# A change to a kernel

A Trainium2 kernel in raw Bass. Each change is traced through the code before it is run; then its result is given, and at the end why.

## The inputs

From the reference program:

~~~python
kernel_name = 'mk_vit_tower_cls_d1_tok_img768_r4_6a9a7d'
~~~

The reference program's inputs, by name, type and shape:

~~~text
x: float32 [32, 3, 84, 84]
cls_tok: float32 [1, 1, 192]
L0_tok_W: float32 [192, 3, 16, 16]
L0_tok_b: float32 [192]
L0_attn_W_attn: float32 [192, 576]
L0_attn_b_attn: float32 [576]
L0_attn_W_proj: float32 [192, 192]
L0_attn_b_proj: float32 [192]
L0_ffn_norm1_w: float32 [192]
L0_ffn_w_qkv: float32 [192, 1152]
L0_ffn_w_out: float32 [768, 192]
L0_ffn_norm2_w: float32 [192]
L0_ffn_w_router: float32 [192, 16]
L0_ffn_w_gate_up: float32 [16, 192, 768]
L0_ffn_w_down: float32 [16, 384, 192]
~~~

## The kernel

This version passes the check below. Parts that the changes do not touch are left out, as marked.

~~~python
from contextlib import ExitStack
import numpy as np
import concourse.bass as bass
from concourse import mybir
F32 = mybir.dt.float32
I32 = mybir.dt.int32
U32 = mybir.dt.uint32
ALU = mybir.AluOpType
ACT = mybir.ActivationFunctionType
AX = mybir.AxisListType
IMAGES, CH, SIDE, PATCH = 32, 3, 84, 16
GRID = SIDE // PATCH
S = GRID * GRID + 1
D = 192
# ... lines 15 to 18 left out
GT = 2
GROUPS = TILES // GT
# ... lines 21 to 38 left out
RT = TILES // 2
# ... lines 40 to 58 left out
for _name, _w in (("bcls", D), ("wpatch", PK * D), ("wqkv1", 2 * 3 * D), ("wproj", 2 * D), ("small", 16),
                  ("bprow", D), ("wqk2", 2 * 5 * 2 * C), ("wv2", 2 * D), ("wout", 6 * D), ("wr", 2 * E),
                  ("w2row", D)):
# ... lines 62 to 68 left out
def build_tower(nc, xp, fw, cst, wgu, wdn, moe_in, resid, parts, out):
    ctx = ExitStack()
    with ctx:
# ... lines 72 to 87 left out
        routed = sb("rows_to_route", [128, 2 * GT * 128])
# ... lines 89 to 91 left out
        rs = [sb("rstd_a", [128, 2 * GT]), sb("rstd_b", [128, GT])]
# ... lines 93 to 97 left out
        banks = ctx.enter_context(nc.psum_tensor("banks", [128, 8, 512], F32))
        ps = [banks[:, i, :] for i in range(8)]
# ... lines 100 to 114 left out
        w2row = fview("w2row")
# ... lines 116 to 129 left out
        def of_group(g, s):
# ... lines 131 to 133 left out
            w.hB, w.zB, w.u = hand[g % 2]
# ... lines 135 to 181 left out
        B = [stage_b(g, 1, probs2[:, :], by_key[:, :], attended2[:, :]) for g in range(GROUPS - 1)]
        B += [stage_b(3, 0, None, front[:, _F["wpatch"][0]:_F["small"][0]], xt_flat)]
# ... lines 184 to 222 left out
        ranks = sb("ranks_first_half", [128, RT * E])
# ... lines 224 to 272 left out
        rs_ready = [sem(f"rs_ready_{n}") for n in range(4)]
# ... lines 274 to 281 left out
        sub_ready = [sem("sub_ready_a"), sem("sub_ready_b")]
# ... lines 283 to 290 left out
        u_ready = [sem("u_ready_a"), sem("u_ready_b")]
        ut_done, ut_ready = sem("ut_done"), sem("ut_ready")
        v2_done, v2_ready = sem("v2_done"), sem("v2_ready")
# ... lines 294 to 300 left out
        wo_done, x2_ready = sem("wo_done"), sem("x2_ready")
# ... lines 302 to 306 left out
        ohs_ready, ranks_done, ranks_read = sem("ohs_ready"), sem("ranks_done"), sem("ranks_read")
# ... lines 308 to 374 left out
        def _(sp):
# ... lines 376 to 396 left out
            def tokens_to_dram(g):
                sp.wait_ge(u_ready[1], g * GT + GT)
                for i in range(IPT):
                    sp.dma_start(real_rows[i][:, g * GT:g * GT + GT, :],
                                 B[g].u[32 * i:32 * i + S, :, :]).then_inc(tokens_out[g % 2], 16)
            for g in range(GROUPS):
# ... lines 403 to 407 left out
                if g == 1:
                    load_front("wqk2", "w2row", rest_w_in)
# ... lines 410 to 455 left out
        def _(pool):
# ... lines 457 to 462 left out
            def rstd(g, n):
                s, cols = ((0, GT), (0, 2 * GT), None, (1, GT))[n]
                pool.wait_ge(ve_ready[n], g + 1)
                pool.tensor_tensor(rs[s][:, 0:cols], ve[s][:, 0:cols], const("neghalf")[:, 0:cols], ALU.pow)\
                    .then_inc(rs_ready[n], 1)
# ... lines 468 to 470 left out
            def a2(g):
# ... lines 472 to 475 left out
                pool.tensor_tensor(w.h, w.h, bprow.unsqueeze(1).to_broadcast([128, GT, D]), ALU.add).then_inc(hb_ready, 1)
            def a3(g):
                if g == 1:
                    pool.memset(B[0].p2[:, :, :, :, S:32], 0.0)
                    pool.wait_ge(patch_done, 4)
                    pool.memset(B[0].ot2, 0.0).then_inc(pads_set, 1)
            def a4(g):
                if g == 3:
                    pool.wait_ge(patch_done, TILES)
                    pool.memset(B[3].ot2, 0.0)
# ... lines 486 to 488 left out
            def b1(g):
                w = B[g]
                if B[g].s == 0:
                    pool.wait_ge(z_ready[1], GROUPS)
                    pool.memset(B[g].p2[:, :, :, :, S:32], 0.0).then_inc(pads_set, 1)
            def b2(g):
                w = B[g]
                for n in range(5):
                    if n == 1 and g < 2:
                        a1(g + 2)
                    pool.wait_ge(rope_mul, g * 5 + (n + 1))
                    to = w.kr if n == 0 else w.qr[:, :, :, n - 1, :]
                    pool.tensor_tensor(to, w.tmp[:, n % 2, :, 0], w.tmp[:, n % 2, :, 1], ALU.add).then_inc(rope_add, 1)
            def b6(g):
                w = B[g]
                rstd(g, 3)
                pool.wait_ge(x2_ready, g * 2 + 2)
                pool.tensor_tensor(hsum[:, bass.ds(g * GT, GT), :], w.hB, w.zB, ALU.add).then_inc(hsum_ready, 1)
            def payload_gates(q):
                pool.wait_ge(gates_set, TOPK * (q + 1))
                pool.tensor_tensor(pay_gates[:, q],
                                   oh[:, q].rearrange("p k t e -> p (k t) e").unsqueeze(2).to_broadcast([128, KT, 2, E]),
                                   gate[:, q].rearrange("p k t -> p (k t)").unsqueeze(2).unsqueeze(3)
                                   .to_broadcast([128, KT, 2, E]), ALU.mult).then_inc(pay_gates_set, 1)
            def payload_rows(q):
                pool.wait_ge(ohs_ready, q + 1)
                pool.tensor_tensor(pay_rows[:, q],
                                   oh[:, q].rearrange("p k t e -> p (k t) e").unsqueeze(2).to_broadcast([128, KT, 2, E]),
                                   rows_const[:, q].unsqueeze(3).to_broadcast([128, KT, 2, E]), ALU.mult)\
                    .then_inc(pay_rows_set, 1)
            lead([a1, a2, a3, a4, nothing, nothing, nothing, a8])
            for g in range(2):
                b2(g)
# ... lines 522 to 524 left out
                b6(g)
                a8(g + 2)
            b2(2)
            b1(3)
            b2(3)
# ... lines 530 to 532 left out
            b6(2)
            b6(3)
# ... lines 535 to 577 left out
        def _(act):
# ... lines 579 to 587 left out
            def mask_rows(w):
                act.activation(w.qr_all[C:C + S, 0].rearrange("p i r q -> p (i r) q"),
                               eye[C:C + S, C:C + S].unsqueeze(1).to_broadcast([S, GI * R, S]), ACT.Copy)
                act.activation(w.kbd2_all[C:C + S, 0].rearrange("p i g k -> p (i g) k"),
                               mask1[C:C + S].unsqueeze(1).to_broadcast([S, GI * G, S]), ACT.Copy).then_inc(mask_b, 1)
# ... lines 593 to 620 left out
            def a4(g):
                w = A[g]
                act.wait_ge(sub_ready[0], g + 1)
                act.activation(w.s3, w.s3, ACT.Exp, scale=HD1 ** -0.5).then_inc(exp_ready[0], 1)
                if g == 0:
                    copy_values(A[1], (2, 3))
            def a5(g):
                w = A[g]
                act.wait_ge(pt_done, g * 2 + 1)
                act.activation(w.pT[:, 0:512], w.ps[3][:, :], ACT.Copy).then_inc(pt_ready, 1)
                act.wait_ge(pt_done, g * 2 + 2)
                act.activation(w.pT[:, 512:768], w.ps[0][:, 0:256], ACT.Copy).then_inc(pt_ready, 1)
            def a7(g):
                w = A[g]
                act.wait_ge(ot_done, g + 1)
                for c in range(2):
                    act.activation(w.fTa[:, 256 * c:256 * c + 256], w.ps[2][0:C, 256 * c:256 * c + 256], ACT.Identity,
                                   bias=small[:, 4 + c:5 + c]).then_inc(ot_ready, 1)
            def b1(g):
                w = B[g]
                act.wait_ge(ut_done, g + 1)
# ... lines 642 to 648 stand in the diff
                act.wait_ge(v2_done, g + 1)
                act.activation(w.v2.rearrange("p t n -> p (t n)"), w.ps[1][:, 0:GT * D], ACT.Copy).then_inc(v2_ready, 1)
            def b3(g):
                w = B[g]
                act.wait_ge(sub_ready[1], g + 1)
                act.activation(w.sc[0:104, :], w.sc[0:104, :], ACT.Exp, scale=HD2 ** -0.5).then_inc(exp_ready[1], 1)
                if g < 2:
                    copy_values(A[g + 2], (2, 3))
            def b4(g):
                w = B[g]
                act.wait_ge(pads_set, 1 if B[g].s else 2)
                act.wait_ge(pt2_done, g * 2 + 1)
                act.activation(w.pT2[:, 0:2 * GT * R * S], w.ps[2][:, 0:2 * GT * R * S], ACT.Copy).then_inc(pbd_a, 1)
            def b5(g):
                w = B[g]
                act.wait_ge(pv2_done, g + 1)
                act.activation(w.ot2_by_image[:, 0:2], w.by_image[:, 0:2], ACT.Copy).then_inc(ot2_a, 1)
            def b6(g):
                w = B[g]
                for t in range(GT):
                    act.wait_ge(x2_ready, g * 2 + (t + 1))
                    act.activation(w.u[:, t, :], w.zB[:, t, :], ACT.Square,
                                   accum_out=ms[:, t:t + 1]).then_inc(sq_ready, 1)
            def b7(g):
                w = B[g]
# ... lines 674 to 678 left out
            def copy_ranks():
                act.wait_ge(ranks_done, 1)
                act.activation(ranks[:, :], ps[5][:, RANKS:RANKS + RT * E], ACT.Copy).then_inc(ranks_read, 1)
# ... lines 682 to 690 left out
            def keys(g):
                w = B[g]
                act.wait_ge(rope_add, g * 5 + 1)
                for n in range(G):
                    last = act.activation(w.kbd2[:, :, :, n, :], w.kr, ACT.Identity,
                                          scale=const("group_of_row", C)[:, n:n + 1])
                last.then_inc(kbd2_ready, 1)
            a2(0)
            for phase in (a3, a4, a5, a7):
                phase(0)
                phase(1)
            b1(0)
            for g in range(2):
                b2(g)
                keys(g)
                a2(g + 2)
                a3(g + 2)
                b3(g)
                b4(g)
                a4(g + 2)
                b5(g)
                a5(g + 2)
                b6(g)
                b1(g + 1)
# ... lines 715 to 733 stand in the diff
            gate_exp(1)
            copy_table(0)
            copy_table(1)
            def copy_x(j):
                act.wait_ge(xtr_done, j + 1)
                act.activation(xT.rearrange("p (c n) -> p c n", c=2)[:, :, rows_of(j)],
                               ps[6][:, 0:256].rearrange("p (c n) -> p c n", c=2)[:, :, rows_of(j)],
                               ACT.Copy).then_inc(xT_ready, 1)
            def silu(j):
                for c in range(NF):
                    act.wait_ge(gate_done, j * NF + (c + 1))
                    act.activation(sg[:, 128 * c:128 * c + TILE], gate_banks[c][:, 0:TILE], ACT.Silu).then_inc(sg_ready, 1)
            def silu_wide(j):
                act.wait_ge(gate_done, parts_of(j + 1))
                act.activation(sg, ps[0][:, 0:FF], ACT.Silu).then_inc(sg_ready, 1)
            def copy_h(j):
                act.wait_ge(htr_done, j - E + 1)
                act.activation(hT[j % 2], ps[4][:, 0:FF], ACT.Copy).then_inc(hT_ready, 1)
            copy_x(0)
            for j in range(E):
# ... lines 754 to 779 left out
        def _(dve):
            def layer_stats(g, n, src, ready, meanwhile=nothing):
# ... lines 782 to 789 left out
                last = dve.tensor_scalar(ve[0][:, 0:GT], mom[:, :, 1], LN_EPS, None, ALU.add)
                if n:
                    last = dve.tensor_scalar(ve[0][:, GT:2 * GT], mom[:, :, 1], 1.0 + RMS_EPS, RMS_EPS * LN_EPS,
                                             ALU.mult, ALU.add)
                last.then_inc(ve_ready[n], 1)
                meanwhile(g - 2)
                dve.wait_ge(rs_ready[n], g + 1)
            def normalise(src, to, first, ready):
                for t in range(GT):
                    last = dve.tensor_scalar(to[:, t, :], src[:, t, :], mom[:, t, 0:1], rs[0][:, first + t:first + t + 1],
                                             ALU.subtract, ALU.mult)
# ... lines 801 to 809 left out
            def less_max(g, n, w, rows):
# ... lines 811 to 815 left out
                last.then_inc(sub_ready[n], 1)
            def softmax(g, n, w, rows):
                row_max(g, n, w, rows)
                less_max(g, n, w, rows)
            def row_sums(g, n, w, rows):
                s3 = w.s3
                dve.wait_ge(exp_ready[n], g + 1)
                dve.tensor_reduce(sm[w.s][0:rows, :], s3, AX.X, ALU.add).then_inc(sum_ready[n], 1)
# ... lines 824 to 828 left out
            dve.tensor_tensor(base[:, :], ps[6][:, 0:D], const("pos"), ALU.add).then_inc(base_ready, 1)
            dve.wait_ge(base_ready, 1)
            def embed(g):
# ... lines 832 to 834 left out
                dve.tensor_tensor(w.h, bank[:, 0:GT * D].rearrange("p (t n) -> p t n", t=GT),
                                  base[:, :].unsqueeze(1).to_broadcast([128, GT, D]), ALU.add).then_inc(h_ready, 1)
# ... lines 837 to 844 left out
            def a3(g):
# ... lines 846 to 848 left out
                for c in range(2):
                    dve.wait_ge(k_ready, g * 2 + (c + 1))
                    last = dve.tensor_tensor(
                        w.kbd[:, c], w.k1[:, c].unsqueeze(2).to_broadcast([C, GI, HC, S]),
                        const("head_of_row", C).unsqueeze(1).unsqueeze(3).to_broadcast([C, GI, HC, S]), ALU.mult)
                last.then_inc(kbd_ready, 1)
            def a4(g):
                w = A[g]
                softmax(g, 0, w, 128)
# ... lines 858 to 862 left out
            def a6(g):
                w = A[g]
                dve.wait_ge(o_done, g + 1)
                dve.tensor_tensor(w.o1.rearrange("p t (h d) -> p (t h) d", h=H1),
                                  w.ps[1][:, 0:GT * D].rearrange("p (h d) -> p h d", d=HD1),
                                  rc[w.s][:, :].unsqueeze(2).to_broadcast([128, NR, HD1]), ALU.mult).then_inc(o_ready, 1)
            def a8(g):
                w = A[g]
                if g >= 2:
                    dve.wait_ge(hsum_ready, g - 1)
                dve.wait_ge(hb_ready, g + 1)
                dve.wait_ge(proj_done, g + 1)
                dve.tensor_tensor(w.hB, w.ps[3][:, 0:GT * D].rearrange("p (t n) -> p t n", t=GT), w.h,
                                  ALU.add).then_inc(h1_ready, 1)
                layer_stats(g, 1, w.hB, h1_ready, b8 if g >= 2 else nothing)
                if g >= 2:
                    dve.wait_ge(tokens_out[g % 2], 16 * IPT)
                    dve.wait_ge(mt_done, g - 1)
                normalise(w.hB, w.u, GT, u_ready[0])
                normalise(w.hB, w.zB, 0, z_ready[1])
            def b2(g):
                w = B[g]
# ... lines 885 to 890 stand in the diff
                    eo = w.ps[(2, 3, 0)[n % 3]][0:C, 0:2 * CT].rearrange("p (e i q) -> p e i q", e=2, i=GI)
                    turn = const("turn", C).rearrange("p (m e q) -> p m e q", m=2, e=2)
                    for m in range(2):
                        last = dve.tensor_tensor(w.tmp[:, n % 2, m], eo,
                                                 turn[:, m].unsqueeze(2).to_broadcast([C, 2, GI, S]), ALU.mult)
                    last.then_inc(rope_mul, 1)
            def b3(g):
                softmax(g, 1, B[g], 104)
                row_max(g + 2, 0, A[g + 2], 128)
                weigh(g)
                less_max(g + 2, 0, A[g + 2], 128)
            def weigh(g):
                w = B[g]
                row_sums(g, 1, w, 104)
                dve.wait_ge(pads_set, 1 if B[g].s else 2)
                for t in range(GT):
                    last = dve.tensor_tensor(
                        w.p2[:, t, :, :, 0:S],
                        w.sc[0:104, t * 12 * S:(t + 1) * 12 * S].rearrange("p (i g k) -> p g i k", i=IPT, g=G),
                        rc[w.s][0:104, 12 * t:12 * t + 12].rearrange("p (i g) -> p g i", i=IPT).unsqueeze(3)
                        .to_broadcast([104, G, IPT, S]), ALU.mult)
                last.then_inc(p2_ready, 1)
            def b4(g):
                w = B[g]
                if g == 0:
                    embed(3)
                dve.wait_ge(pt2_done, g * 2 + 2)
                dve.tensor_copy(w.pT2[:, 2 * GT * R * S:], w.ps[3][:, 0:GT * R * S]).then_inc(pbd_d, 1)
            def b5(g):
# ... lines 920 to 938 stand in the diff
                dve.tensor_copy(lg[:, bass.ds(g * (GT * E), GT * E)], w.ps[2][:, 0:GT * E]).then_inc(lg_ready, 1)
            done = [0]
            def then(ins):
                done[0] += 1
                ins.then_inc(r_dve, 1)
                dve.wait_ge(r_dve, done[0])
            def choose(q):
                ts = range(RT * q, RT * q + RT)
                tiles = slice(RT * q, RT * q + RT)
                dve.wait_ge(lg_ready, (q + 1) * RT // GT)
                for t in ts:
                    last = dve.max(top[:, t, :], lg[:, t * E:(t + 1) * E])
                then(last)
                dve.tensor_tensor(gap[:, :], top[:, tiles, 1], top[:, tiles, 0], ALU.subtract).then_inc(gap_ready, 1)
                for t in ts:
                    last = dve.max_index(topi[:, t, :], top[:, t, :], lg[:, t * E:(t + 1) * E])
                then(last)
                then(dve.tensor_scalar(topf[:, :, :], topi[:, tiles, 0:TOPK].rearrange("p t k -> p k t"),
                                       const("unrouted"), None, ALU.add))
                then(dve.tensor_tensor(oh[:, q].rearrange("p k t e -> p (k t) e"),
# ... lines 959 to 963 left out
                dve.tensor_tensor(ohs[:, q, 0:RT], oh[:, q, 0], oh[:, q, 1], ALU.add).then_inc(ohs_ready, 1)
                if q == 0:
                    dve.wait_ge(ohs_ready, 1)
                    dve.tensor_reduce(first_sum[:, :], ohs[:, 0, 0:RT].rearrange("p t e -> p e t"), AX.X, ALU.add)\
                        .then_inc(sum_set, 1)
            def place(q):
                dve.wait_ge(eg_ready, q + 1)
                then(dve.tensor_scalar(den[:, :], eg[:, :], 1.0, None, ALU.add))
                dve.reciprocal(gate[:, q, 0], den[:, :]).then_inc(gates_set, 1)
                dve.wait_ge(gates_set, TOPK * q + 1)
                dve.tensor_tensor(gate[:, q, 1], eg[:, :], gate[:, q, 0], ALU.mult).then_inc(gates_set, 1)
                if q == 0:
                    dve.wait_ge(ranks_read, 1)
                else:
                    dve.wait_ge(ranks_done, 2)
                rank = ranks[:, :] if q == 0 else ps[5][:, RANKS:RANKS + RT * E]
                then(dve.tensor_tensor(pick[:, :, :], oh[:, q].rearrange("p k t e -> p k (t e)"),
                                       rank.unsqueeze(1).to_broadcast([128, TOPK, RT * E]), ALU.mult))
                then(dve.tensor_reduce(slot[:, q], pick[:, :, :].rearrange("p k (t e) -> p (k t) e", e=E), AX.X, ALU.add))
                for k in range(TOPK):
                    dve.tensor_tensor(spot[:, q, k, :, 0:TILE], ramp[:, 0:TILE].unsqueeze(1).to_broadcast([128, RT, TILE]),
                                      slot[:, q, k * RT:k * RT + RT].unsqueeze(2).to_broadcast([128, RT, TILE]),
                                      ALU.is_equal).then_inc(spot_ready, 1)
            lead([a1, nothing, a3, a4, a5, a6, nothing, a8])
            for g in range(2):
                b2(g)
                a3(g + 2)
                b3(g)
                b4(g)
                b5(g)
                a5(g + 2)
                b6(g)
                a8(g + 2)
# ... lines 997 to 1012 stand in the diff
            choose(1)
            place(1)
            dve.tensor_copy(cnt[:, :], ps[5][:, RANKS + RT * E:]).then_inc(cnt_ready, 1)
            fixed = slice(0, TILE)
            dve.wait_ge(fold_done, 1)
            dve.tensor_scalar(ent_rows[fixed, 0, 0:E], ps[3][fixed, 0:E], float(TOKENS), None, ALU.add).then_inc(rows_in, 1)
            then(dve.scalar_tensor_tensor(apart[fixed, 0:E], ps[3][fixed, 0:E], 0.0, const("apart")[fixed, 0:E],
                                          ALU.is_ge, ALU.mult))
            dve.scalar_tensor_tensor(ent_rows[fixed, 1, 0:E], ps[3][fixed, E:2 * E], float(TOPK * TOKENS),
                                     apart[fixed, 0:E], ALU.add, ALU.add).then_inc(rows_in, 1)
            dve.wait_ge(fold_done, 2)
            dve.tensor_copy(ent_gates[fixed, 0:E], ps[4][fixed, 0:E]).then_inc(gates_in, 1)
            dve.wait_ge(cnt_ready, 1)
            then(dve.tensor_tensor(over_step, cnt[:, :].unsqueeze(2).to_broadcast([128, E, LEVELS]),
                                   const("levels").unsqueeze(1).to_broadcast([128, E, LEVELS]), ALU.is_gt))
            then(dve.tensor_reduce(etl[:, :], over_step, AX.X, ALU.add))
            then(dve.tensor_tensor(lessed, etl[:, :].unsqueeze(1).to_broadcast([128, E, E]),
                                   const("less").rearrange("p (a b) -> p a b", a=E), ALU.mult))
            then(dve.tensor_reduce(est[:, :], lessed, AX.X, ALU.add))
            dve.tensor_scalar(first_at[:, :], est[:, :], float(QUARTER), float(128 - TILE), ALU.mult, ALU.add)
            then(dve.tensor_tensor(een[:, :], est[:, :], etl[:, :], ALU.add))
            flat_slot = slot[:, :, :].rearrange("p q a -> p (q a)")
            def over_lists():
                then(dve.tensor_scalar(parts_used[:, :], ramp[0:1, 0:LISTED], float(SHARED), een[0:1, E - 1:E],
                                       ALU.mult, ALU.is_lt))
                then(dve.tensor_reduce(ef[:, 2 * NL:], parts_used[:, :], AX.X, ALU.add))
                dve.tensor_scalar(ef[:, 2 * NL:], ef[:, 2 * NL:], float(E), None, ALU.add)
# ... lines 1040 to 1042 left out
                then(dve.tensor_reduce(e0, le, AX.X, ALU.add))
                then(dve.tensor_scalar(e0, e0, float(E - 1), None, ALU.min))
                then(dve.tensor_scalar(e1, e0, -1.0, float(E - 1), ALU.mult, ALU.add))
                dve.tensor_copy(ei[:, :], ef[:, :]).then_inc(eid_ready, 1)
            def over_tiles():
                then(dve.tensor_tensor(chosen, oh[:, :, :, :, :].rearrange("p q k t e -> p (q k t) e"),
                                       first_at[:, :].unsqueeze(1).to_broadcast([128, 2 * KT, E]), ALU.mult))
                then(dve.tensor_reduce(over_start, chosen, AX.X, ALU.add))
                then(dve.tensor_tensor(over_start, over_start, flat_slot, ALU.add))
                then(dve.tensor_tensor(over_rank, over_start.unsqueeze(2).to_broadcast([128, 2 * KT, LISTED]),
                                       const("tiles").unsqueeze(1).to_broadcast([128, 2 * KT, LISTED]), ALU.is_ge))
                then(dve.tensor_reduce(over_level, over_rank, AX.X, ALU.add))
            def over_payload():
                dve.scalar_tensor_tensor(over_slot, over_level, -128.0, over_start, ALU.mult, ALU.add)
                then(dve.scalar_tensor_tensor(over_number, flat_slot, float(TILE), over_level, ALU.is_ge, ALU.mult))
                then(dve.tensor_tensor(chosen, ramp[:, 1:E + 1].unsqueeze(1).to_broadcast([128, 2 * KT, E]),
                                       over_number.unsqueeze(2).to_broadcast([128, 2 * KT, E]), ALU.is_equal))
                dve.tensor_tensor(pay_over[:, :, 0], chosen, rows_const[:, :, :, 1].rearrange("p q a -> p (q a)").unsqueeze(2).to_broadcast([128, 2 * KT, E]),
                                  ALU.mult).then_inc(over_pay, 1)
                dve.tensor_tensor(pay_over[:, :, 1], chosen,
                                  gate[:, :, :, :].rearrange("p q k t -> p (q k t)").unsqueeze(2)
                                  .to_broadcast([128, 2 * KT, E]), ALU.mult).then_inc(over_pay, 1)
# ... lines 1065 to 1069 left out
            def over_entries():
                dve.wait_ge(over_read, 1)
                dve.tensor_copy(ent_gates[:, E:], over_list[:, E:E + LISTED])
                dve.scalar_tensor_tensor(apart[:, E:], over_list[:, 0:LISTED], 0.0, const("apart")[:, E:],
                                         ALU.is_ge, ALU.mult)
                then(dve.tensor_scalar(over_dest[:, 0:LISTED], over_list[:, 0:LISTED], float(TOPK * TOKENS), None, ALU.add))
                dve.tensor_tensor(ent_rows[:, 1, E:], over_dest[:, 0:LISTED], apart[:, E:], ALU.add).then_inc(over_in, 1)
                then(dve.tensor_scalar(over_row[:, 0:LISTED], over_dest[:, 0:LISTED], float(TOKENS), -float(TOKENS),
                                       ALU.is_ge, ALU.mult))
                dve.tensor_tensor(ent_rows[:, 0, E:], over_dest[:, 0:LISTED], over_row[:, 0:LISTED],
                                  ALU.add).then_inc(over_in, 1)
            def gated(j):
                if j >= 2:
                    dve.wait_ge(y_done, j - 1)
                for c in range(NF):
                    dve.wait_ge(up_done, j * NF + (c + 1))
                    dve.wait_ge(sg_ready, j * NF + (c + 1))
                    dve.tensor_tensor(hT[j % 2][:, 128 * c:128 * c + TILE], up_banks[c][:, 0:TILE],
                                      sg[:, 128 * c:128 * c + TILE], ALU.mult).then_inc(hT_ready, 1)
            def gated_wide(j):
                dve.wait_ge(up_done, parts_of(j + 1))
                dve.wait_ge(sg_ready, parts_of(j + 1))
                dve.tensor_tensor(hh, ps[2][:, 0:FF], sg, ALU.mult).then_inc(hh_ready, 1)
            def scaled_y(j):
                dve.wait_ge(y_done, j + 1)
                rows = rows_of(j)
                dve.tensor_scalar(xy[rows, j * D:j * D + D], ps[5][rows, 0:D], ent_gates[rows, j:j + 1], None,
                                  ALU.mult).then_inc(y_ready, 1)
# ... lines 1098 to 1123 left out
            for n in range(PIECES):
                cols = piece(n)
                dve.wait_ge(piece_in[n], 32)
                dve.tensor_tensor(halves[1][:, cols], halves[1][:, cols], flat_h[:, cols], ALU.add).then_inc(piece_sum, 1)
                dve.wait_ge(piece_sum, n + 1)
                dve.tensor_tensor(halves[0][:, cols], halves[0][:, cols], halves[1][:, cols], ALU.add).then_inc(piece_ready, 1)
        @block.tensor
        def _(pe):
# ... lines 1132 to 1142 left out
            def keep_busy(bank, count):
                for _ in range(count):
                    mm(bank[:, 0:96], eye, eye[:, 0:96], start=True, stop=True)
# ... lines 1146 to 1242 left out
            def b1(g):
                w = B[g]
                if g == 0:
                    keep_busy(w.ps[0], 4)
                elif g < 3:
                    pe.wait_ge(x2_ready, g * 2)
                pe.wait_ge(u_ready[0], g + 1)
                turned(w.ps[0], w.u).then_inc(ut_done, 1)
            def b2(g):
                w = B[g]
                pe.wait_ge(rest_w_in, 16)
                pe.wait_ge(ut_ready, g * 2 + 2)
                for t in range(GT):
                    for k in range(2):
                        last = mm(w.ps[1][:, D * t:D * t + D], w.fTb[:, 256 * k + 128 * t:256 * k + 128 * t + 128],
                                  wv2[:, k, :], start=(k == 0), stop=(k == 1))
                last.then_inc(v2_done, 1)
                if g in (1, 2):
                    pe.wait_ge(lg_ready, g)
                for n in range(5):
                    if n >= 3:
# ... lines 1264 to 1271 stand in the diff
                                      real(w.fTb, k), start=(k == 0), stop=(k == 1))
                    last.then_inc(eo_done, 1)
            def b3(g):
                w = B[g]
                pe.wait_ge(rope_add, g * 5 + 5)
# ... lines 1277 to 1284 stand in the diff
                            last = mm(w.ps[t][0:104, G * S * i:G * S * (i + 1)],
                                      w.qr_all[0:(C + S, C)[e], e, IPT * t + i].rearrange("p r q -> p (r q)"),
                                      w.kbd2_all[0:(C + S, C)[e], e, IPT * t + i].rearrange("p g k -> p (g k)"),
                                      start=(e == 0), stop=(e == 1))
                    last.then_inc(s_done[1], 1)
            def b4(g):
                w = B[g]
                if g == 0:
# ... lines 1293 to 1299 stand in the diff
                        a = (n % 2) * GT * 104 + 104 * t
                        last = pe.transpose(w.ps[(2, 2, 3)[n]][:, a:a + 104], w.p2[:, t, n].rearrange("p i k -> p (i k)"),
                                            eye[0:104, 0:104])
                    if n:
                        last.then_inc(pt2_done, 1)
            def b5(g):
                w = B[g]
                pe.wait_ge(pbd_a, g + 1)
                pe.wait_ge(pbd_d, g + 1)
                probs = w.pT2.rearrange("p (n t r q) -> p n t r q", n=G, t=GT, r=R)
                attended = w.by_image.rearrange("p i (k t) q -> p i t k q", t=GT)
                for t in range(GT):
                    for n in range(2):
                        for i in range(IPT):
                            rows = slice(32 * i, 32 * i + 32)
                            mm(attended[64 * n:64 * n + 64, i, t, 0:R], w.v2[rows, t, 64 * n:64 * n + 64],
                               probs[rows, n, t], start=True, stop=True, tile_position=(32 * i, 64 * n))
                for t in range(GT):
                    for odd in range(2):
                        for i in range(IPT):
                            rows = slice(32 * i, 32 * i + 32)
                            last = mm(attended[64 * odd:64 * odd + 64, i, t, R:R + 2], w.v2[rows, t, 128:192],
                                      probs[rows, 2, t].rearrange("p (r o) q -> p r o q", o=2)[:, :, odd],
                                      start=True, stop=True, tile_position=(32 * i, 64 * odd))
                last.then_inc(pv2_done, 1)
            def b6(g, tiles=range(GT)):
                w = B[g]
                pe.wait_ge(ot2_a, g + 1)
                pe.wait_ge(ot2_d, g + 1)
                for t in tiles:
                    for k in range(6):
                        last = mm(w.ps[(3, 0)[t]][:, 0:D], w.ot2[:, k, t, :],
                                  wout[:, k, :], start=(k == 0), stop=(k == 5))
                    last.then_inc(wo_done, 1)
            def b7(g):
                w = B[g]
                keep_busy(w.ps[1], (0, 0, 0, 8)[g])
                turned(w.ps[1], w.u, lambda t: (u_ready[1], g * GT + t + 1)).then_inc(mt_done, 1)
            def b8(g):
                w = B[g]
                pe.wait_ge(mt_ready, g + 1)
                for t in range(GT):
                    for k in range(2):
                        last = mm(w.ps[2][:, E * t:E * t + E], w.fTr[:, 256 * k + 128 * t:256 * k + 128 * t + 128],
                                  wr[:, k, :], start=(k == 0), stop=(k == 1))
                last.then_inc(lg_done, 1)
            pe.wait_ge(fill_set, 1)
            for _ in range(13):
                mm(ps[7][:, 0:96], zeros[:, 0:128], zeros[:, 0:96], start=True, stop=True)
# ... lines 1349 to 1355 stand in the diff
                    last = mm(ps[5][:, RANKS + (t + 1) * E:], const("ones"),
                              ohs[:, q, t].unsqueeze(1).to_broadcast([128, RT - t, E]),
                              start=False, stop=(q == 0 and t == RT - 1))
                if q:
                    last = mm(ps[5][:, RANKS:], const("ones"),
                              first_sum[:, :].unsqueeze(1).to_broadcast([128, RT + 1, E]), start=False, stop=True)
                last.then_inc(ranks_done, 1)
            def table(n, q):
                pay, pay_set = ((pay_rows, pay_rows_set), (pay_gates, pay_gates_set))[n]
                pe.wait_ge(pay_set, q + 1)
                for k in range(TOPK):
                    pe.wait_ge(spot_ready, q * TOPK + k + 1)
                    for t in range(RT):
                        last = mm(ps[n][32 * t:32 * t + 32, 0:TILE],
                                  pay[:, q, k * RT + t].rearrange("p v e -> p (v e)"), spot[:, q, k, t, 0:TILE],
                                  start=(q == 0 and k == 0), stop=(q == 1 and k == TOPK - 1), tile_position=(0, 32 * t))
                if q:
                    last.then_inc(table_done, 1)
            def fold(n):
                pe.wait_ge(table_ready, n + 1)
# ... lines 1376 to 1402 left out
            a5(1)
            a7(0)
            a6(1)
            a8(0)
            a7(1)
            a8(1)
            b1(0)
            for g in range(2):
                b2(g)
                a3(g + 2)
                b3(g)
                a4(g + 2)
                b4(g)
                b5(g)
                a5(g + 2)
                b6(g)
                a6(g + 2)
                b1(g + 1)
                a7(g + 2)
                b7(g)
# ... lines 1423 to 1439 stand in the diff
            b8(2)
            b7(3)
            keep_busy(ps[7], 3)
            b8(3)
            table(0, 0)
            keep_busy(ps[7], 5)
            ranks(1)
            keep_busy(ps[7], 6)
            table(0, 1)
            table(1, 0)
            fold(0)
            table(1, 1)
            fold(1)
            def x_turn(j):
                pe.wait_ge(gathered[j % GATHERS], j // GATHERS * 16 + 16)
                n = TILE if j < E else 128
                pe.transpose(ps[6][:, 0:n], xy[0:n, j * D:j * D + 128], eye[0:n, 0:n])
                pe.transpose(ps[6][:, 128:128 + n], xy[0:n, j * D + 64:j * D + D], eye[0:n, 0:n]).then_inc(xtr_done, 1)
            def gate_and_up(j):
                banks = (gate_banks, up_banks)
# ... lines 1460 to 1531 left out
            keep_busy(ps[7], 10)
# ... lines 1533 to 1592 left out
def kernel(x, cls_tok, L0_tok_W, L0_tok_b, L0_attn_W_attn, L0_attn_b_attn, L0_attn_W_proj, L0_attn_b_proj,
# ... lines 1594 to 1621 left out
    put("w2row", np.broadcast_to(f(L0_ffn_norm2_w)[None], (128, D)))
# ... lines 1623 to 1645 left out
~~~

## The check

Each version is built for the chip and then run in the instruction-level simulator with its race detector on. The run must end, and the outputs must be finite and agree with the reference within bounds. A version can fail by a data race, a semaphore race, a deadlock, NaN or inf, wrong values, a read of memory that it has not written, or a refusal by the build. The simulator fills memory that was never written with NaN and refuses most reads of bytes that still belong to an earlier tile.

## Change 1, to the kernel above

~~~diff
--- before.py
+++ after.py
@@ -642,7 +642,7 @@
                 for c in range(2):
                     act.activation(w.fTb[:, 256 * c:256 * c + 256], w.ps[0][0:C, 256 * c:256 * c + 256], ACT.Identity,
                                    scale=small[:, 6 + c:7 + c]).then_inc(ut_ready, 1)
-                if g in (0, 3):
+                if g == 0:
                     mask_rows(w)
             def b2(g):
                 w = B[g]
@@ -715,19 +715,20 @@
                 a7(g + 2)
                 b7(g)
             b2(2)
+            keys(2)
             b1(3)
-            keys(2)
+            b2(3)
+            mask_rows(B[3])
             gate_exp(0)
-            b2(3)
-            copy_ranks()
             keys(3)
             b3(2)
+            copy_ranks()
             b4(2)
+            b5(2)
             b3(3)
-            b5(2)
+            b6(2)
             b4(3)
             b5(3)
-            b6(2)
             b6(3)
             b7(2)
             b7(3)
@@ -885,6 +886,10 @@
                 for n in range(5):
                     if n == 1 and g < 2:
                         a1(g + 2)
+                    if n == 1 and g == 3:
+                        softmax(2, 1, B[2], 104)
+                    if n == 2 and g == 3:
+                        weigh(2)
                     dve.wait_ge(eo_done, g * 5 + (n + 1))
                     if n >= 2:
                         dve.wait_ge(rope_add, g * 5 + (n - 1))
@@ -920,19 +925,26 @@
                 w = B[g]
                 dve.wait_ge(pv2_done, g + 1)
                 dve.tensor_copy(w.ot2_by_image[:, 2:4], w.by_image[:, 2:4]).then_inc(ot2_d, 1)
-            def b6(g):
-                w = B[g]
-                for t in range(GT):
-                    dve.wait_ge(wo_done, g * GT + (t + 1))
-                    dve.tensor_tensor(w.zB[:, t, :], w.ps[(3, 0)[t]][:, 0:D], w.zB[:, t, :], ALU.add).then_inc(x2_ready, 1)
+            def attended_sum(g, t):
+                w = B[g]
+                dve.wait_ge(wo_done, g * GT + (t + 1))
+                dve.tensor_tensor(w.zB[:, t, :], w.ps[(3, 0)[t]][:, 0:D], w.zB[:, t, :], ALU.add).then_inc(x2_ready, 1)
+            def mean_square(g):
                 dve.wait_ge(sq_ready, g * GT + GT)
                 dve.tensor_scalar(ve[1][:, :], ms[:, :], 1.0 / D, RMS_EPS, ALU.mult, ALU.add).then_inc(ve_ready[3], 1)
+            def rows_to_route(g):
+                w = B[g]
+                dve.wait_ge(rs_ready[3], g + 1)
+                for t in range(GT):
+                    dve.scalar_tensor_tensor(w.u[:, t, :], w.zB[:, t, :], rs[1][:, t:t + 1], w2row,
+                                             ALU.mult, ALU.mult).then_inc(u_ready[1], 1)
+            def b6(g):
+                for t in range(GT):
+                    attended_sum(g, t)
+                mean_square(g)
                 if g < 2:
                     a6(g + 2)
-                dve.wait_ge(rs_ready[3], g + 1)
-                for t in range(GT):
-                    dve.scalar_tensor_tensor(w.u[:, t, :], w.zB[:, t, :], rs[1][:, t:t + 1], w2row,
-                                             ALU.mult, ALU.mult).then_inc(u_ready[1], 1)
+                rows_to_route(g)
             def b8(g):
                 w = B[g]
                 dve.wait_ge(lg_done, g + 1)
@@ -997,16 +1009,17 @@
             b2(2)
             choose(0)
             b2(3)
-            softmax(2, 1, B[2], 104)
-            weigh(2)
+            b4(2)
+            b5(2)
+            place(0)
             softmax(3, 1, B[3], 104)
-            b4(2)
+            attended_sum(2, 0)
             weigh(3)
-            b5(2)
+            attended_sum(2, 1)
+            mean_square(2)
             b4(3)
-            place(0)
             b5(3)
-            b6(2)
+            rows_to_route(2)
             b6(3)
             b8(2)
             b8(3)
@@ -1264,8 +1277,10 @@
                         pe.wait_ge(rope_mul, g * 5 + (n - 2))
                     if g < 2 and n == 4:
                         a2(g + 2)
-                    if g == 3 and n == 4:
-                        ranks(0)
+                    if g == 2 and n == 4:
+                        b1(3)
+                    if g == 3 and n == 1:
+                        b3(2)
                     for e in range(2):
                         for k in range(2):
                             last = mm(w.ps[(2, 3, 0)[n % 3]][0:C, CT * e:CT * e + CT], wqk2[:, k, (n + 4) % 5, e, :],
@@ -1277,8 +1292,6 @@
                 pe.wait_ge(kbd2_ready, g + 1)
                 pe.wait_ge(mask_b, 1 if g < 3 else 2)
                 pe.wait_ge(v2_ready, g + 1)
-                if g == 2:
-                    pe.wait_ge(ranks_read, 1)
                 for t in range(GT):
                     for i in range(IPT):
                         for e in range(2):
@@ -1293,7 +1306,7 @@
                     for t in range(GT):
                         patch(3, t)
                 else:
-                    keep_busy(w.ps[3], (0, 8, 4, 0)[g])
+                    keep_busy(w.ps[3], (0, 8, 0, 0)[g])
                 pe.wait_ge(p2_ready, g + 1)
                 for n in range(G):
                     for t in range(GT):
@@ -1349,7 +1362,7 @@
             def ranks(q):
                 pe.wait_ge(ohs_ready, q + 1)
                 if q == 0:
-                    pe.wait_ge(v2_ready, 3)
+                    pe.wait_ge(sub_ready[1], 3)
                 pe.wait_ge(sum_set, 1)
                 mm(ps[5][:, RANKS:], const("before"), ohs[:, q].rearrange("p t e -> p (t e)"), start=True, stop=False)
                 for t in range(RT):
@@ -1423,17 +1436,14 @@
                 a8(g + 2)
                 b8(g)
             b2(2)
-            b1(3)
             b2(3)
-            b3(2)
+            ranks(0)
+            b4(2)
+            b5(2)
             b3(3)
-            b4(2)
-            keep_busy(B[2].ps[0], 8)
-            b5(2)
+            b6(2)
             b4(3)
-            b6(2, range(1))
             b5(3)
-            b6(2, range(1, GT))
             b6(3)
             b7(2)
             keep_busy(ps[7], 3)
~~~

### Trace

1. The hunks.
- ACT `b1`: `mask_rows` only for g == 0.
- ACT tail: `keys(2)`, `b1(3)`, `b2(3)`, `mask_rows(B[3])`, `gate_exp(0)`, `keys(3)`, `b3(2)`, `copy_ranks`, `b4(2)`, `b5(2)`, `b3(3)`, `b6(2)`, `b4(3)`, `b5(3)`, `b6(3)`.
- DVE `b2(3)`: `softmax(2)` before n=1, `weigh(2)` before n=2.
- DVE `b6` is split into `attended_sum`, `mean_square`, `rows_to_route`.
- DVE tail is reordered around them, with `place(0)` earlier.
- PE `b2`: `b1(3)` inside `b2(2)` at n=4, `b3(2)` inside `b2(3)` at n=1, `ranks(0)` taken out.
- PE `b3`: the `ranks_read` wait is removed. PE `b4(2)`: no filler.
- `ranks(0)`: waits `sub_ready[1] >= 3` instead of `v2_ready >= 3`.
- PE tail: `b2(2)`, `b2(3)`, `ranks(0)`, `b4(2)`, `b5(2)`, `b3(3)`, `b6(2)`, `b4(3)`, `b5(3)`, `b6(3)`.

2. Banks. B[0..2] are built with s=1 and B[3] with s=0. `ranks` in `ps[5]` beside `w.ps[1]` points to banks 4 to 7 for B[2] and 0 to 3 for B[3]. The stage lines are left out, so this is the consistent reading. `by_image` puts each image's row tile apart, apparently one bank per image.

3. Deadlock, first part. PE `b2(2)` at n=4 waits `rope_mul >= 12`, which DVE `b2(2)` supplies, then `b1(3)` waits `u_ready[0] >= 4`, set by DVE `a8(3)`, already past. ACT `keys(2)` needs `rope_add >= 11` from Pool; then ACT `b1(3)` needs `ut_done` 4. PE `b2(3)` needs `ut_ready` 8, and `v2` and n=0 follow. DVE `b2(3)` n=0 raises `rope_mul` to 16.

4. Does `softmax(2)` inside `b2(3)` block itself? It needs `s_done[1]` from PE `b3(2)`, which stands before PE's n=1 matmuls. That needs `rope_add` 15 (Pool `b2(2)`), `kbd2_ready` 3 (`keys(2)`), `mask_b` 1 and `v2_ready` 3. None depends on DVE's n=1.

5. `weigh(2)` waits `exp_ready[1] >= 3`. ACT `b3(2)` stands behind `keys(3)`, which needs `rope_add >= 16`, hence `rope_mul` 16, already given at n=0. `gate_exp(0)` presumably depends on `gap_ready`, from `choose(0)`, also earlier. DVE n=2 then needs `rope_add` 16. PE n=3 and n=4 need `rope_mul` 16 and 17. The chain advances.

6. Remaining tail. `ranks(0)` needs `ohs_ready` 1, `sum_set` and `sub_ready[1]` 3, all set. PE `b4(2)` needs `p2_ready` 3 from `weigh(2)`. ACT `copy_ranks`, `b4(2)`; DVE `b4(2)`; PE `b5(2)`; then `b5(2)` on ACT and DVE. `place(0)` needs `ranks_read` 1, given before ACT `b4(2)`. PE `b3(3)` needs `mask_b` 2 and `kbd2_ready` 4, both given. `attended_sum(2,0)` needs `wo_done` 5 from PE `b6(2)`, which stands before PE `b4(3)`. `weigh(3)` needs ACT `b3(3)`, which stands before ACT `b6(2)`. `x2_ready` becomes 5 and 6; ACT supplies `sq_ready` 6; `mean_square(2)` passes. DVE `b4(3)` and `b5(3)` follow PE `b4(3)` and `b5(3)`. `rows_to_route(2)` needs `rs_ready[3]` 3 from Pool `b6(2)`; Pool's left-out lines before it may wait on `place(0)`, which is earlier. No cycle is found.

7. Bank 5. Can `ranks(0)` overwrite scores being read? `pe.wait_ge(sub_ready[1], 3)` follows `less_max(2)`, the last reader. The value copy out of bank 5 finished earlier, since `b3(2)` waited `v2_ready` 3 in PE order. The removed `ranks_read` wait guarded scores written after ranks; the scores now come first.

8. Then `copy_ranks` reads bank 5 while PE may reach `b5(2)`, whose image-1 output touches it; overlap would be a `PSUM_COLLISION`. PE `b5(2)` has `pe.wait_ge(pbd_a, g + 1)`, and `pbd_a` 3 comes from ACT `b4(2)`, behind `copy_ranks`. The Trainium skill's PSUM page calls the ScalarE queue strict FIFO, so the read is over. The later `start=True` clears written-bits only of a finished ranks group, as `stop` closed it.

9. Other banks. PE `b4(2)` writes banks 6 and 7, free since `rope_add` 15. PE `b6(2)` writes 7 and 4 after `ot2_a` and `ot2_d` reach 3. `b7(2)` rewrites bank 4 after `u_ready[1]` 5, behind both `attended_sum(2, t)` on DVE. PE `b1(3)` writes bank 0, outside the banks of `b2(2)`; its n=2 successor waits for `ut_ready` 8 first. `keep_busy(ps[7], 3)` follows the same `u_ready` waits.

10. Single statistics buffers. `ms` is rewritten by ACT `b6(3)` only after `x2_ready` 7, issued on DVE behind `mean_square(2)`. `ve[1]` is rewritten after `rs_ready[3]` 3. `rs[1]` is rewritten after `ve_ready[3]` 4, which follows `rows_to_route(2)`. The `sq_ready` wait is kept.

11. Does the new `b1(3)` endanger `fTb`? `ut_done` 4 now fires before PE's n=4 matmuls of `b2(2)`, which read `real(w.fTb, k)` of B[2], and ACT `b1(3)` then writes B[3]'s `fTb`. If both names were one buffer this would race. The definition is left out. `tmp` must differ between B[2] and B[3]: DVE `b2(3)` n=0 has no wait on `rope_add` 15 even before the change. `v2` must differ too, so B[3] has a set of its own for at least those. `fTb` stays open, not a shown fault.

12. `tmp` of B[3] against `sc` and `p2` of B[2]: these are now interleaved, and earlier places of `place(0)` against B[3]'s scores likewise. Allocation lines are left out. `sm` and `rc` are picked by `w.s`, 1 against 0, so they are apart.

13. `mask_rows(B[3])` writes rows from C on; PE `b3(3)` waits `mask_b` 2, and `b3(2)` waits only 1, met by the g=0 call. Increments come from ACT alone. `pads_set` values 1 and 2 are untouched. New waits on `sub_ready[1]` see a single incrementing engine, so no semaphore race appears. Operands of the split functions are unchanged and legal.

14. No printed line yields a fault; every wait chain resolves. The riskiest new access is the ACT write of B[3]'s `fTb` beside B[2]'s last key/query matmuls, closed only by separate storage in lines not shown. For bank 5, the closing line is `pe.wait_ge(pbd_a, g + 1)`. The forecast is a pass, with a data race as the main alternative.

Verdict before the run: it passes the check (chance of passing: 66 in 100).

### Result

The version passed the check. It also gave the right result on a Trainium2 chip.

## Why change 1 passed

A near version failed with a data race:

~~~text
PsumBankConflict: PSUM bank conflict (core 0): PE WRITE(banks) and the earlier Activation READ(banks) both use PSUM bank 5, partitions 0-31, and nothing orders them: the earlier instruction is Activation instruction #154 and engine PE is only synchronized with Activation instructions through #153.
Prior Instruction I-2236 : ACT Activation wait:S[ranks_done]>=1 out=[dt.float32@ranks_first_half_set:[[64, 128], [1, 64]]] in=[dt.float32@banks_set+2992:[[4096, 128], [1, 64]], 0, 1, 0] func=ActivationFunctionType.Copy  update:S[ranks_read]++1
[cut]
~~~

From that version to this one:

~~~diff
--- before.py
+++ after.py
@@ -723,6 +723,6 @@
             keys(3)
             b3(2)
+            copy_ranks()
             b4(2)
-            copy_ranks()
             b5(2)
             b3(3)
@@ -1363,5 +1363,5 @@
                 pe.wait_ge(ohs_ready, q + 1)
                 if q == 0:
-                    pe.wait_ge(v2_ready, 3)
+                    pe.wait_ge(sub_ready[1], 3)
                 pe.wait_ge(sum_set, 1)
                 mm(ps[5][:, RANKS:], const("before"), ohs[:, q].rearrange("p t e -> p (t e)"), start=True, stop=False)
@@ -1438,6 +1438,6 @@
             b2(2)
             b2(3)
+            ranks(0)
             b4(2)
-            ranks(0)
             b5(2)
             b3(3)
~~~

`ranks(0)` and, on the likely reading of the left-out `by_image`, `b5(2)` both write PSUM bank 5. `copy_ranks` reads it on ACT between them. The change removes the explicit guard in PE `b3`, `pe.wait_ge(ranks_read, 1)`, so the next PE write needs another order. `b5` supplies it with `pe.wait_ge(pbd_a, g + 1)`: ACT's `b4(2)` raises `pbd_a` to 3, and `copy_ranks()` now stands ahead of `b4(2)` on the same in-order ACT queue.

In the near version `copy_ranks()` stood after `b4(2)`. Its message fits: the read is Activation #154, while PE is synchronized only through #153, likely the `pbd_a` copy. I-2236 waits `ranks_done` and updates `ranks_read`, which names `copy_ranks`. The PE writer is cut from the message; a `b5(2)` matmul is likely. Of the three hunks, the move of `copy_ranks()` puts the read before the increment PE waits for. The other two put `ranks(0)` ahead of PE `b4(2)`, and so ahead of its `p2_ready` wait, and make it wait for `sub_ready[1]` instead of `v2_ready`.

The rule comes from the message and from the Trainium skill's PSUM page: two engines may not touch one bank and 32-partition quadrant unordered, even at different columns. The page measured this as `PSUM_COLLISION` with wrong reads. The near version on a chip: not run. The passing version also gave the right result on the chip.

The trace in hindsight. The forecast was right. Step 8 decided it: `pbd_a` 3 comes from ACT `b4(2)`, behind `copy_ranks`, exactly the order the near version lacked.

Step 9 is false in "`b7(2)` rewrites bank 4": the code is `turned(w.ps[1], w.u, ...)`, bank 5 on the trace's own map. The wait for `u_ready[1]` 5 is counted right.

Step 2's bank map and step 11's `fTb` storage rested on left-out lines, and step 5 guessed that `gate_exp(0)` depends on `gap_ready`. The message confirms ranks in bank 5. The pass reports no race on `fTb`, nor on the buffers left open in step 12, and no deadlock through the unseen lines.

To carry over. When a wait on a PSUM reader's own semaphore is removed, find the increment that the next writer of that bank still waits for. Check that the read stands before that increment on the reader's in-order queue.
